# A change to a kernel

A Trainium2 kernel in raw Bass. Each change is traced through the code before it is run; then its result is given, and at the end why.

## The inputs

From the reference program:

~~~python
kernel_name = 'mk_flamingo_gated_d4_seqx_r4_48f84c'
~~~

The reference program's inputs, by name, type and shape:

~~~text
x: float32 [8, 256, 512]
fside_S2_0: float32 [256]
ctx_2048: float32 [8, 256, 512]
mask_SxS2_bc0: bool [256, 256]
mask_BxS2_bk0: bool [8, 256]
g_xattn: float32 [4]
g_ffn: float32 [4]
L0_xattn_k: float32 [32, 512]
L0_ffn_W_up: float32 [2048, 512]
L0_ffn_W_gate: float32 [2048, 512]
L0_ffn_W_down: float32 [512, 2048]
L1_xattn_w: float32 [512]
L1_xattn_u: float32 [512]
L1_ffn_weight: float32 [512, 512]
L1_ffn_scale_weight: float32 [512]
L1_ffn_bias: float32 [512]
L2_xattn_Wq: float32 [512, 512]
L2_xattn_bq: float32 [512]
L2_xattn_Wk: float32 [128, 512]
L2_xattn_bk: float32 [128]
L2_xattn_Wv: float32 [128, 512]
L2_xattn_bv: float32 [128]
L2_xattn_Wo: float32 [512, 512]
L2_xattn_bo: float32 [512]
L2_ffn_W_syn: float32 [2048, 512]
L2_ffn_b_syn: float32 [2048]
L2_ffn_W_out: float32 [512, 2048]
L2_ffn_b_out: float32 [512]
L2_ffn_gamma: float32 [512]
L2_ffn_beta: float32 [512]
L3_xattn_wq: float32 [512, 2048]
L3_xattn_wk: float32 [512, 512]
L3_xattn_wv: float32 [512, 512]
L3_xattn_wo: float32 [2048, 512]
L3_xattn_wk_ctx: float32 [512, 512]
L3_xattn_wv_ctx: float32 [512, 512]
L3_xattn_q_norm_w: float32 [128]
L3_xattn_k_norm_w: float32 [128]
L3_ffn_up_weight: float32 [2048, 512]
L3_ffn_down_weight: float32 [512, 2048]
L3_ffn_up_scale: float32 [2048]
L3_ffn_down_scale: float32 [512]
L3_ffn_output_scale: float32 [1]
~~~

## The kernel

This version passes the check below. Parts that the changes do not touch are left out, as marked.

~~~python
import math
from contextlib import ExitStack
import numpy as np
import concourse.bass as bass
from concourse import mybir
F32 = mybir.dt.float32
F16 = mybir.dt.float16
BF16 = mybir.dt.bfloat16
U8 = mybir.dt.uint8
U16 = mybir.dt.uint16
ALU = mybir.AluOpType
ACT = mybir.ActivationFunctionType
AX = mybir.AxisListType
P = 128
B, S, D = 8, 256, 512
TT = S // P
KD = D // P
E = 2048
KE = E // P
NTILES = B * TT
# ... lines 21 to 40 left out
    def enter(self, i, per, trips, first=0):
# ... lines 42 to 47 left out
def build(nc, t):
# ... lines 49 to 51 left out
    with ctx:
# ... lines 53 to 56 left out
        X = sb("x_stream", [P, NTILES, D])
# ... lines 58 to 60 left out
        area_g = sb("area_g", [P, 5120])
        xn = sb("xn", [P, 2, TT, D])
# ... lines 63 to 65 left out
        ident = sb("ident", [P, P])
        identb = sb("ident_bf", [P, P], BF16)
# ... lines 68 to 78 left out
        psum = ctx.enter_context(nc.psum_tensor("psum", [P, 8, 512], F32))
        def view(area, byte, shape, dt=F32):
            n = int(np.prod(shape)) * (4 if dt == F32 else 1 if dt == U8 else 2)
            v = area[:, byte // 4:(byte + n + 3) // 4]
            if dt != F32:
                v = v.bitcast(dt)
            if len(shape) == 2:
                v = v.rearrange("p (a b) -> p a b", a=shape[0])
            if len(shape) == 3:
                v = v.rearrange("p (a b c) -> p a b c", a=shape[0], b=shape[1])
            return v
# ... lines 90 to 94 left out
        def sig(name):
            if name not in sems:
                sems[name] = sem(name)
            return sems[name]
# ... lines 99 to 178 left out
        def load_chunk(eng, j, name, c):
            earlier = [i for i in range(j) if staged[i][0] == staged[j][0]]
            if earlier:
                eng.wait_ge(sig("stage_free"), earlier[-1] + 1)
            eng.dma_start(staged[j][1], t[name][:, c * CH:(c + 1) * CH]).then_inc(chunk_loaded(j)[0], 16)
        def prep_load(sp, prep):
            mats, steps, n1 = prep
            for j, pas, k, c in steps:
                load_chunk(sp, j, mats[k][0], c)
# ... lines 188 to 206 left out
        def prep_act(act, prep, sub, hi_count):
# ... lines 208 to 210 left out
            for j, pas, k, c in steps:
# ... lines 212 to 218 left out
                if kind == "split":
                    nc.scalar.activation(mats[k][3][:, c * CH:(c + 1) * CH], staged[j][1], ACT.Copy,
                                         scale=S1(f"s_{mats[k][0]}")).then_inc(sig("prep_high"), 1)
# ... lines 222 to 256 left out
        def ternary_chunk(dve, chain, prep, n):
            mats, steps, n1 = prep
            j, pas, k, c = steps[n]
# ... lines 260 to 265 left out
        def split_chunk(dve, chain, prep, n):
            mats, steps, n1 = prep
            j, pas, k, c = steps[n]
# ... lines 269 to 448 left out
        def act_stage0(act):
# ... lines 450 to 452 left out
            for k in range(KD):
                nc.scalar.activation(view(area_a, 8192 + 8192 * k, [2048]), cT[:, k].rearrange("p b s -> p (b s)"), ACT.Square,
                                     accum_out=ctx_sums[:, k:k + 1]).then_inc(sig("ctx_squares_ready"), 1)
# ... lines 456 to 604 left out
        def act_stage12(act):
# ... lines 606 to 643 left out
            for b in range(B):
                for j in range(NJ):
                    n = b * NJ + j
                    act.wait_ge(sig("up_gate_ready"), 2 * n + 1)
                    nc.scalar.activation(th[:, j % 2, :], psum[:, 2 + 2 * (j % 2), :], ACT.Tanh,
                                         scale=S1("half_up")).then_inc(sig("tanh_ready"), 1)
# ... lines 650 to 863 left out
        def row(name):
            return t[name].partition_broadcast(P)
# ... lines 866 to 884 left out
        def squares34(act):
            act.wait_ge(sig("raw34_scaled"), 1)
            for m, (name, n) in enumerate(PARTS34):
                o = offs34[name]
                nc.scalar.activation(square_junk[:, 0:n], raw34[:, o:o + n], ACT.Square,
                                     accum_out=part[:, m:m + 1]).then_inc(sig("square34_ready"), 1)
                act.wait_ge(sig("square34_ready"), m + 1)
        def mask_rows(act, s, c):
            nc.scalar.activation(KM4[64:P, s, c], mask_u8[64:P, 2 * (s % 2) + c, :].unsqueeze(1).broadcast_to([64, G2, S]), ACT.Copy,
                                 scale=-BIG).then_inc(sig("mask4_built"), 1)
# ... lines 895 to 943 left out
        BIG = 60000.0
        QS, KS, MS = 2.0 ** 7, 2.0 ** 14, 2.0 ** -6
# ... lines 946 to 1038 left out
        def pool_stage4(pool, pc):
            front_rstd(pool, pc, 0, 1, 4)
            def bias(i, st):
# ... lines 1042 to 1054 left out
        def pe_stage4(pe):
# ... lines 1056 to 1093 left out
            def scores(i, st, u):
                if u % 4 == 0:
                    q_turned(i, st, u // 4)
                if u == 0 and st % 2 == 0:
                    pe.wait_ge(sig("kT4_ready"), at(i, st // 2, 1, 1))
                    pe.wait_ge(sig("kT4_odd_ready"), at(i, st // 2, 1, 1))
                    pe.wait_ge(sig("kT4_copied"), at(i, st // 2, 48, 48))
                for hh in range(4):
                    if hh % 2 == 0:
                        need(pe, "max4_ready", nth(i, st, 2 * G2, 2 * u - (3 if opening4(i, st) and st == 0 else 1) + hh // 2))
                    for c in range(2):
                        last = nc.tensor.matmul(psum[64 * c:64 * c + 64, score_bank4(i, st, u) + hh // 2, (hh % 2) * S:(hh % 2 + 1) * S],
                                                Q4[:, st % 4, 4 * u + hh, 64 * c:64 * c + 64], KM4[:, st % 4, c, u, :], start=True, stop=True)
                    if hh % 2:
                        last.then_inc(sig("s4_ready"), 1)
# ... lines 1109 to 1272 left out
        def act_stage4(act):
# ... lines 1274 to 1300 left out
            def max_out(i, st, hf):
                act.wait_ge(sig("mt4_ps_ready"), nth(i, st, 2, hf + 1))
                need(act, f"mx4_row{hf}", nth(i, st, 16, 0))
                nc.scalar.activation(mx4[0:HALF, hf, :], psum[0:HALF, 0, 0:P // 2].bitcast(BF16), ACT.Copy,
                                     scale=MS).then_inc(sig("mx4_ready"), 1)
# ... lines 1306 to 1315 left out
            def oT_out(i, st):
                act.wait_ge(sig("oT4_ps_ready"), nth(i, st, 1, 1))
                need(act, "y4_ready", nth(i, st, 1, 0))
                nc.scalar.activation(oT4, psum[:, 1, :].rearrange("p (k n) -> p k n", k=KD), ACT.Copy).then_inc(sig("oT4_ready"), 1)
            for n in range(1, B + 1):
                for t_ in range(TT):
                    act.wait_ge(sig("xT_ready"), fcount(None, n % 8, 3 + n // 8, TT, t_ + 1))
                    nc.scalar.activation(xTh[:, n % 2, :, t_ * P:(t_ + 1) * P], psum[:, 0, :].rearrange("p (k n) -> p k n", k=KD),
                                         ACT.Copy, scale=LN_SCALE).then_inc(sig("xT_high_ready"), 1)
                    if n == B and t_ == 0:
                        k_even(0, 0)
                if n == 2:
                    act.wait_ge(sig("tables_loaded"), 64)
                    for m, (b_, w) in enumerate(((b2_q, D), (b2_kv, 2 * P))):
                        nc.scalar.activation(square_junk4[:, 0:w], b_, ACT.Square, accum_out=part[:, 8 + m:9 + m]).then_inc(sig("bound_sums_ready"), 1)
# ... lines 1331 to 1394 left out
        def dve_stage4(dve, dc):
            def low_ctx(i, par):
                dve.wait_ge(sig("ctx_part_high_ready"), at(i, par, 1, 1))
                nc.vector.scalar_tensor_tensor(out=cl, in0=cb, scalar=S1("s_ctx"), in1=ch, op0=ALU.mult,
                                               op1=ALU.subtract).then_inc(sig("ctx_part_low_ready"), 1)
# ... lines 1400 to 1410 left out
            def k_low(i, par):
# ... lines 1412 to 1414 left out
                nc.vector.tensor_tensor(k_stack[:, :, :, HD2:2 * HD2].rearrange("p t g d -> p (t g) d"), k_nat,
                                        k_stack[:, :, :, 0:HD2].rearrange("p t g d -> p (t g) d"), ALU.subtract).then_inc(sig("k4_stacked"), 1)
# ... lines 1417 to 1420 left out
            def q_low(i, st):
                dve.wait_ge(sig("q4_high_ready"), nth(i, st, 1, 1))
                nc.vector.tensor_tensor(q_stack[:, :, 2 * HD2:3 * HD2], q_nat.rearrange("p (h d) -> p h d", h=H2),
                                        q_stack[:, :, 0:HD2], ALU.subtract).then_inc(sig("q4_stacked"), 1)
# ... lines 1425 to 1439 left out
            def x_scale(i, par, xi):
                dve.wait_ge(sig("front_rstd"), fcount(i, par, 4, 1, 1))
                for t_ in range(TT):
                    nc.vector.tensor_scalar(xn[:, par % 2, t_, :], X[:, xi * TT + t_, :], mv[:, t_, 0:1], rstd[:, t_:t_ + 1],
                                            ALU.subtract, ALU.mult).then_inc(sig("xn_ready"), 1)
            def x_low(i, par, t_):
                dve.wait_ge(sig("xT_high_ready"), fcount(i, par, 3, TT, t_ + 1))
                nc.vector.scalar_tensor_tensor(out=xTl[:, par % 2, :, t_ * P:(t_ + 1) * P],
                                               in0=psum[:, 0, :].rearrange("p (k n) -> p k n", k=KD), scalar=LN_SCALE,
                                               in1=xTh[:, par % 2, :, t_ * P:(t_ + 1) * P], op0=ALU.mult,
                                               op1=ALU.subtract).then_inc(sig("front_bank_free"), 1)
# ... lines 1451 to 1468 left out
            def constants4():
                dve.wait_ge(sig("tables_loaded"), 64)
# ... lines 1471 to 1652 left out
        def sp_stage5(sp):
            sp.wait_ge(sig("stage_done"), 1)
            for dst, name in ((b5_syn, "b2_syn"), (b5_out, "b2_out"), (gamma5, "gamma"), (beta5, "beta")):
                sp.dma_start(dst, row(name)).then_inc(sig("tables_loaded"), 16)
# ... lines 1657 to 1660 left out
            sp.dma_start(norm_w6[:, 0, :], row("qn_w")).then_inc(sig("tables_loaded"), 16)
            sp.dma_start(norm_w6[:, 1, :], row("kn_w")).then_inc(sig("tables_loaded"), 16)
            sp.dma_start(tri_raw, t["c_tri"]).then_inc(sig("tables_loaded"), 16)
            for j, pas, k, c in prep6[1][2:]:
                load_chunk(sp, j, prep6[0][k][0], c)
            sp.wait_ge(sig("stage_free"), prep6[1][13][0] + 1)
            sp.dma_start(first_ctx6, t["ctxT"][:, :, 0, :]).then_inc(sig("ctx_part_loaded"), 16)
            sp.wait_ge(sig("count5_ready"), B * FINE * TT)
            sp.dma_start(rope6[:, 0], t["c_rope"]).then_inc(sig("tables_loaded"), 16)
            sp.dma_start(rope6[:, 1], t["c_rope"]).then_inc(sig("tables_loaded"), 16)
        def pool_stage5(pool, pc):
# ... lines 1672 to 1694 left out
            def finish(b, t_, part_):
# ... lines 1696 to 1701 left out
                if part_ == 2:
                    nc.gpsimd.tensor_tensor(xt, xt, y, ALU.add).then_inc(sig("x5_added"), 1)
# ... lines 1704 to 1720 left out
            for t_ in range(TT):
                for part_ in range(3):
                    finish(B - 2, t_, part_)
                pool.wait_ge(sig("x5_added"), TT * (B - 2) + t_ + 1)
# ... lines 1725 to 1727 left out
        def pe_stage5(pe):
# ... lines 1729 to 1735 left out
            def synapse(b, n):
# ... lines 1737 to 1739 left out
                if b == 0 and n in (0, 2):
                    pe.wait_ge(sig("stage_free"), prep5[1][2 * n + 3][0] + 1)
# ... lines 1742 to 1757 left out
            def out(b, n):
                t_, c = divmod(n, 4)
                pe.wait_ge(sig("h5_low_ready5"), 8 * b + n + 1)
                if b == 0 and n == 0:
                    pe.wait_ge(sig("stage_free"), prep5[1][-1][0] + 1)
# ... lines 1763 to 1794 left out
            for j in (1, 3, 0, 2):
                pe.wait_ge(sig("stage_free"), prep6[1][13 if j in SELF else 1][0] + 1)
# ... lines 1797 to 1803 left out
        def act_stage5(act):
            act.wait_ge(sig("tables_loaded"), 128)
            act.wait_ge(sig("weights5_tables"), 1)
            nc.scalar.activation(z5[0][:, 0, :], b5_syn, ACT.Square, accum_out=part[:, 27:28]).then_inc(sig("bound_sums_ready"), 1)
            def compare(b, k, t_):
# ... lines 1809 to 1815 left out
                nc.scalar.activation(junk5[t_], z5[b % 3][:, t_, :], ACT.Sign, bias=fine5[:, par, t_:t_ + 1], scale=-1.0,
                                     accum_out=signs5[:, t_:t_ + 1]).then_inc(sig("count5_ready"), 1)
            def high(b, n):
                t_, c = divmod(n, 4)
                act.wait_ge(sig("h5_ps_ready"), 8 * b + n + 1)
                nc.scalar.activation(h5h[t_][:, 4 * c:4 * c + 4, :], psum[:, 4 + n % 2, :].rearrange("p (k q) -> p k q", k=4),
                                     ACT.Copy, scale=S1("k5")).then_inc(sig("h5_high_ready"), 1)
            def x_high(b, t_):
                act.wait_ge(sig("xT_ready"), fcount(0, b, 5, TT, t_ + 1))
                nc.scalar.activation(xTh[:, b % 2, :, t_ * P:(t_ + 1) * P], psum[:, 0, :].rearrange("p (k n) -> p k n", k=KD),
                                     ACT.Copy, scale=LN_SCALE).then_inc(sig("xT_high_ready"), 1)
# ... lines 1827 to 1835 left out
        def dve_stage5(dve, dc):
            dve.wait_ge(sig("tables_loaded"), 128)
# ... lines 1838 to 1903 left out
            def low(b, n):
                t_, c = divmod(n, 4)
                dve.wait_ge(sig("h5_high_ready"), 8 * b + n + 1)
                nc.vector.scalar_tensor_tensor(out=h5l[t_][:, 4 * c:4 * c + 4, :], in0=psum[:, 4 + n % 2, :].rearrange("p (k q) -> p k q", k=4),
                                               scalar=S1("k5"), in1=h5h[t_][:, 4 * c:4 * c + 4, :], op0=ALU.mult,
                                               op1=ALU.subtract).then_inc(sig("h5_low_ready5"), 1)
            def x_stats(b, xi):
                for t_ in range(TT):
                    dc.step(nc.vector.bn_stats(stats[:, t_, :], X[:, xi * TT + t_, :]))
# ... lines 1913 to 1916 left out
            def x_scale(b, xi):
                dve.wait_ge(sig("front_rstd"), fcount(0, b, 5, 1, 1))
                for t_ in range(TT):
                    nc.vector.tensor_scalar(xn[:, b % 2, t_, :], X[:, xi * TT + t_, :], mv[:, t_, 0:1], rstd[:, t_:t_ + 1],
                                            ALU.subtract, ALU.mult).then_inc(sig("xn_ready"), 1)
# ... lines 1922 to 1924 left out
            def x_low(b, t_):
                dve.wait_ge(sig("xT_high_ready"), fcount(0, b, 4, TT, t_ + 1))
                nc.vector.scalar_tensor_tensor(out=xTl[:, b % 2, :, t_ * P:(t_ + 1) * P],
                                               in0=psum[:, 0, :].rearrange("p (k n) -> p k n", k=KD), scalar=LN_SCALE,
                                               in1=xTh[:, b % 2, :, t_ * P:(t_ + 1) * P], op0=ALU.mult,
                                               op1=ALU.subtract).then_inc(sig("front_bank_free"), 1)
# ... lines 1931 to 1937 left out
            def y_scale(b, t_):
                dve.wait_ge(sig("rstd5_ready"), b * TT + t_ + 1)
                nc.vector.tensor_scalar(y5[:, t_, :], y5[:, t_, :], mv5[:, t_, 0:1], rstd5[:, t_:t_ + 1],
                                        ALU.subtract, ALU.mult).then_inc(sig("scaled5_ready"), 1)
            CHUNKS5 = {k: (k - 1,) for k in range(1, 10)}
            CHUNKS5.update({10: (9, 10, 11), 11: (12, 13), 12: (14, 15)})
            for p in range(-1, B + 1):
# ... lines 1945 to 1947 left out
                for k in range(COARSE):
# ... lines 1949 to 1959 left out
                    if 1 <= bx <= B and k == 2:
                        if bx == B:
                            dve.wait_ge(sig("x5_added"), TT)
# ... lines 1963 to 1998 left out
        quad6 = pair + [(2 + n, view(area_g, 8192 + 4096 * n, [CH])) for n in range(2)]
# ... lines 2000 to 2004 left out
        prep6o = add_prep(6, [("w3_o", 8, "split", flat(area_c, 0, 8192), flat(area_a, 32768, 8192))],
                          [(n, view(a, at_, [CH])) for n, (a, at_) in enumerate(((area_b, 24576), (area_b, 28672), (area_a, 24576),
                                                                                   (area_a, 28672)))], True)
        w6 = {m[0]: [w.rearrange("p (k n) -> p k n", k=KD) for w in (m[3], m[4])] for m in prep6[0]}
        w3_o = [view(area_c, 0, [KE, D], F16), view(area_a, 32768, [KE, D], F16)]
# ... lines 2010 to 2023 stand in the diff
        sum6, rsum6 = small6[:, 20:24], small6[:, 24:28]
        key_w6 = sb("key_w6", [P, P])
        norm_w6 = xn[:, 1, 0, 0:2 * P].rearrange("p (w d) -> p w d", w=2)
        tri6 = sb("tri6", [P, P], BF16)
        tri_raw = xn[:, 1, 0, 2 * P:3 * P]
        SC6 = float(P) ** -0.5
        PV6 = 32768.0
        XN_TOP = 1.001 * float(D) ** 0.5
        NK6 = [3 * P, 4 * P]
        def sp_stage6(sp):
# ... lines 2034 to 2045 stand in the diff
                w = norm_w6[:, wq, :].unsqueeze(1)
                dc.step(nc.vector.tensor_tensor(rope6[:, wq, :, 0, :], rope6[:, wq, :, 0, :], w.broadcast_to([P, TT, P]), ALU.mult))
                for a, b in ((slice(0, 64), slice(64, P)), (slice(64, P), slice(0, 64))):
# ... lines 2049 to 2052 left out
            dc.step(nc.vector.tensor_scalar(tri6[:, :], tri_raw, -1.0, None, ALU.mult))
            for s, m in (("q6", "w3_q"), ("k6", "w3_k"), ("v6", "w3_v")):
# ... lines 2055 to 2058 left out
            dc.link(nc.vector.tensor_scalar(S1("top6"), S1("v6"), XN_TOP * NORM * LN_SCALE, None, ALU.mult))
# ... lines 2060 to 2065 left out
            for s in ("v6", "vc6"):
# ... lines 2067 to 2069 left out
        UNITS = B * TT * G3
        SELF, CTX = (0, 2), (4, 6)
        FIRST_BANK = (0, 1, 2, 3, 4, 5, 6, 1)
        near_n6, near_r6 = [xn[:, 1, n, :].rearrange("p (h d) -> p h d", h=4) for n in range(2)]
# ... lines 2074 to 2077 left out
        def ctx_part6(b):
            return first_ctx6 if b == 0 else kT6[:, b % 2, 0:2].rearrange("p n g k -> p (n g k)").rearrange("p (k s) -> p k s", k=KD)
# ... lines 2080 to 2090 left out
        def number_chunks():
            order = [("k", 0, 0), ("k", 0, 2), ("q", 0), ("k", 0, 4), ("k", 0, 6)]
            for u in range(UNITS):
                b, w = divmod(u, 8)
                if u + 1 < UNITS:
# ... lines 2096 to 2099 left out
            for n, c in enumerate(order):
                turned = c[0] == "q" or c[2] in SELF
                chunk_no[c] = (n, turns)
                turns += turned
        number_chunks()
        def place(u):
            b, w = divmod(u, 8)
            t_, g = divmod(w, G3)
            return b, w, t_, g
        def key_block(j):
            return 2 + (j // 2) % 2 if j < 4 else (j // 2) % 2
        def pool_stage6(pool, pc, y_root, finish):
# ... lines 2112 to 2129 left out
            def query_chunk(u):
                b, w, t_, g = place(u)
# ... lines 2132 to 2146 left out
            for u in range(UNITS):
                b, w, t_, g = place(u)
                if u + 1 < UNITS:
# ... lines 2150 to 2154 left out
        def pe_stage6(pe):
            def project_kv(b, j):
# ... lines 2157 to 2160 left out
                else:
                    pe.wait_ge(sig("v6_ready"), 4 * b + j // 2)
# ... lines 2163 to 2165 left out
            def turn_k(b, j):
# ... lines 2167 to 2169 left out
                for g in range(G3):
                    last = nc.tensor.transpose(psum[:, kv_bank(b, j), g * P:(g + 1) * P], key_bufs(b, j)[1][:, g, :], ident[:, :])
                last.then_inc(sig("kT6_ps_ready"), 1)
            def project_q(u):
                b, w, t_, g = place(u)
# ... lines 2175 to 2177 left out
            def turn_q(u):
                pe.wait_ge(sig("r6_ready"), chunk_no["q", u][0] + 1)
                for h in range(4):
                    last = nc.tensor.transpose(psum[:, 7, h * P:(h + 1) * P], rq6[:, h, :], ident[:, :])
                last.then_inc(sig("qT6_ps_ready"), 1)
            def turn_x(b, t_):
                pe.wait_ge(sig("xn_ready"), fcount(0, b, 6, TT, t_ + 1))
                pe.wait_ge(sig("front_bank_free"), fcount(0, b, 6, TT, t_ + 1))
                for k in range(KD):
                    last = nc.tensor.transpose(psum[:, 0, k * P:(k + 1) * P], xn[:, 0, t_, k * P:(k + 1) * P], ident[:, :])
                last.then_inc(sig("xT_ready"), 1)
            def scores(n):
                u, h = divmod(n, 4)
                b, w, t_, g = place(u)
                nk = NK6[t_]
                if h == 0:
# ... lines 2194 to 2225 stand in the diff
                b, w, t_, g = place(u)
                if u == 0 and half == 0:
                    pe.wait_ge(sig("stage_free"), prep6o[1][-1][0] + 1)
# ... lines 2229 to 2249 left out
            pe.wait_ge(sig("v6_ready"), 1)
# ... lines 2251 to 2257 left out
            turn_x(1, 1)
            pe.wait_ge(sig("v6_ready"), 4)
            scores(0)
# ... lines 2261 to 2266 stand in the diff
                if h == 1:
                    if u:
                        project_out(u - 1, 0)
                    if b + 1 < B and w % 2:
                        turn_k(b + 1, w - 1)
                if u == UNITS - 1 and h == 1:
                    pe.wait_ge(sig("bound_sums_ready"), 4)
                    nc.tensor.matmul(psum[:, 7, 0:1], ones[:, :], part[:, 24:25], start=True, stop=True).then_inc(sig("prep_total"), 1)
                if h == 2:
                    if b + 1 < B:
                        project_kv(b + 1, w)
                    if u + 1 < UNITS:
                        turn_q(u + 1)
# ... lines 2280 to 2285 stand in the diff
                        pe.wait_ge(sig("n6_ready"), chunk_no["k", b + 1, 6][0] + 1)
                        turn_x(b + 2, 0)
# ... lines 2288 to 2296 stand in the diff
        def act_stage6(act):
            def split_ctx(b):
                act.wait_ge(sig("ctx_part_loaded"), 16 * (B + b + 1))
                if b >= 2:
                    act.wait_ge(sig("o6_ready"), 8 * (b - 1))
                src = ctx_part6(b)
                for t_ in range(TT):
                    nc.scalar.activation(split6[:, b % 2, t_, 0], src[:, :, t_ * P:(t_ + 1) * P], ACT.Copy,
                                         scale=S1("s_ctx")).then_inc(sig("ctx_part_high_ready"), 1)
            def key_in(b, j):
# ... lines 2307 to 2312 left out
                nc.scalar.activation(r_, src, ACT.Square, scale=s)
                nc.scalar.activation(n_, src, ACT.Copy, scale=s).then_inc(sig("n6_ready"), 1)
            def value_in(b, j):
                act.wait_ge(sig("v6_ps_ready"), 4 * b + j // 2 + 1)
                nc.scalar.activation(v6[:, b % 2, key_block(j), 0, :], psum[:, kv_bank(b, j), :], ACT.Copy,
                                     scale=S1("v6" if j < 4 else "vc6")).then_inc(sig("v6_high_ready"), 1)
            def query_in(u):
                act.wait_ge(sig("q6_ps_ready"), u + 1)
                src = psum[:, 7, :].rearrange("p (h d) -> p h d", h=4)
                nc.scalar.activation(rq6, src, ACT.Square, scale=S1("q6"))
                nc.scalar.activation(nq6, src, ACT.Copy, scale=S1("q6")).then_inc(sig("n6_ready"), 1)
            def query_out(u):
# ... lines 2325 to 2327 left out
                nc.scalar.activation(qT6[:, u % 2], psum[:, 7, :].rearrange("p (h q) -> p h q", h=4), ACT.Copy).then_inc(sig("qT6_ready"), 1)
            def x_high(b, t_):
                act.wait_ge(sig("xT_ready"), fcount(0, b, 6, TT, t_ + 1))
                nc.scalar.activation(xTh[:, b % 2, :, t_ * P:(t_ + 1) * P], psum[:, 0, :].rearrange("p (k n) -> p k n", k=KD),
                                     ACT.Copy, scale=LN_SCALE).then_inc(sig("xT_high_ready"), 1)
# ... lines 2333 to 2350 stand in the diff
                    act.wait_ge(sig("y6_ready"), u)
                nc.scalar.activation(oT6[:, 0], psum[:, 6, :].rearrange("p (h q) -> p h q", h=4), ACT.Copy,
                                     scale=1.0 / PV6).then_inc(sig("oT6_high_ready"), 1)
            def output_high(n):
                j, pas, k, c = prep6o[1][n]
                act.wait_ge(*chunk_loaded(j))
                nc.scalar.activation(prep6o[0][k][3][:, c * CH:(c + 1) * CH], staged[j][1], ACT.Copy,
                                     scale=S1("s_w3_o")).then_inc(sig("prep_high"), 1)
# ... lines 2359 to 2375 left out
            for n in range(4 * UNITS):
                u, h = divmod(n, 4)
                b, w, t_, g = place(u)
# ... lines 2379 to 2384 stand in the diff
                if h == 1 and w == 1 and b + 1 < B:
                    split_ctx(b + 1)
                if h == 2:
# ... lines 2388 to 2392 left out
                    if u + 1 < UNITS:
                        query_out(u + 1)
                if h == 3 and u + 2 < UNITS:
                    query_in(u + 2)
                if h == 3 and w >= 6 and b + 2 <= B:
                    x_high(b + 2, w - 6)
                if u == UNITS - 8 and h == 3:
                    act.wait_ge(sig("tables_loaded"), 256)
# ... lines 2401 to 2407 stand in the diff
                src = ctx_part6(b)
                for t_ in range(TT):
                    dve.wait_ge(sig("ctx_part_high_ready"), B + TT * b + t_ + 1)
                    nc.vector.scalar_tensor_tensor(out=split6[:, b % 2, t_, 1], in0=src[:, :, t_ * P:(t_ + 1) * P], scalar=S1("s_ctx"),
                                                   in1=split6[:, b % 2, t_, 0], op0=ALU.mult,
                                                   op1=ALU.subtract).then_inc(sig("ctx_part_low_ready"), 1)
            def begin(c, n_, r_, tab):
                no, turns = chunk_no[c]
                dve.wait_ge(sig("n6_ready"), no + 1)
                dc.link(nc.vector.reduce_sum(squares6[:, no % 2, :], r_, AX.X))
# ... lines 2418 to 2432 left out
            def key_out(b, j):
                dve.wait_ge(sig("kT6_ps_ready"), 4 * b + j // 2 + 1)
                nc.vector.tensor_copy(kT6[:, b % 2, key_block(j)], psum[:, kv_bank(b, j), :].rearrange("p (g n) -> p g n", g=G3)).then_inc(sig("kT6_ready"), 1)
            def query_begin(u):
                begin(("q", u), nq6, rq6, rope6[:, 0, place(u)[2], 0, :])
            def query_end(u):
                end(("q", u), rq6, True)
            def x_stats(b):
                for t_ in range(TT):
                    dc.step(nc.vector.bn_stats(stats[:, t_, :], X[:, (b % B) * TT + t_, :]))
# ... lines 2443 to 2446 left out
            def x_scale(b):
                dve.wait_ge(sig("front_rstd"), fcount(0, b, 6, 1, 1))
                for t_ in range(TT):
                    nc.vector.tensor_scalar(xn[:, 0, t_, :], X[:, (b % B) * TT + t_, :], mv[:, t_, 0:1], rstd[:, t_:t_ + 1],
                                            ALU.subtract, ALU.mult).then_inc(sig("xn_ready"), 1)
            def x_low(b, t_):
                dve.wait_ge(sig("xT_high_ready"), fcount(0, b, 5, TT, t_ + 1))
                nc.vector.scalar_tensor_tensor(out=xTl[:, b % 2, :, t_ * P:(t_ + 1) * P],
                                               in0=psum[:, 0, :].rearrange("p (k n) -> p k n", k=KD), scalar=LN_SCALE,
                                               in1=xTh[:, b % 2, :, t_ * P:(t_ + 1) * P], op0=ALU.mult,
                                               op1=ALU.subtract).then_inc(sig("front_bank_free"), 1)
# ... lines 2458 to 2478 stand in the diff
                                               in1=oT6[:, 0], op0=ALU.mult, op1=ALU.subtract).then_inc(sig("oT6_ready"), 1)
            def value_low(b, j):
                dve.wait_ge(sig("v6_high_ready"), 4 * b + j // 2 + 1)
                nc.vector.scalar_tensor_tensor(out=v6[:, b % 2, key_block(j), 1, :], in0=psum[:, kv_bank(b, j), :],
                                               scalar=S1("v6" if j < 4 else "vc6"), in1=v6[:, b % 2, key_block(j), 0, :],
                                               op0=ALU.mult, op1=ALU.subtract).then_inc(sig("v6_ready"), 1)
            def output_low(n):
                j, pas, k, c = prep6o[1][n]
                HI6[0] += 1
                dve.wait_ge(sig("prep_high"), HI6[0])
                nc.vector.scalar_tensor_tensor(out=prep6o[0][k][4][:, c * CH:(c + 1) * CH], in0=staged[j][1], scalar=S1("s_w3_o"),
                                               in1=prep6o[0][k][3][:, c * CH:(c + 1) * CH], op0=ALU.mult,
                                               op1=ALU.subtract).then_inc(sig("stage_free"), 1)
            def x_add(tile):
                xt = X[:, tile, :]
# ... lines 2494 to 2509 left out
            dve.wait_ge(sig("x5_added"), 2 * TT)
# ... lines 2511 to 2524 left out
            x_low(1, 0)
            x_low(1, 1)
            maximum(0)
# ... lines 2528 to 2533 stand in the diff
                    if w == 7 and b + 2 <= B:
                        x_low(b + 2, 0)
                    if w == 0 and 1 <= b and b + 1 <= B:
                        x_low(b + 1, 1)
                    if u >= 5 and (u - 2) % G3 == 3:
# ... lines 2539 to 2545 stand in the diff
                    if w % 2 and b + 1 < B:
                        key_out(b + 1, w - 1)
                    if w == 6 and b + 2 <= B:
                        x_scale(b + 2)
                    if u + 1 < UNITS:
                        query_end(u + 1)
                if h == 3:
# ... lines 2553 to 2555 left out
                        low_ctx(b + 1)
                    if w == 5 and b + 2 <= B:
# ... lines 2558 to 2572 stand in the diff
            nc.vector.tensor_scalar(part[:, 28:29], psum[:, 7, 0:1], 1e-30, None, ALU.max).then_inc(sig("bound_squares_ready"), 1)
            dve.wait_ge(sig("bound_roots_ready"), 3)
            dc.step(nc.vector.tensor_scalar(up_scale, up_scale, part[:, 29:30], 2.0 ** 6 / LN_SCALE, ALU.mult, ALU.mult))
# ... lines 2576 to 2579 left out
            dc.link(nc.vector.tensor_tensor(S1("y7"), part[:, 30:31], out_scale, ALU.mult))
            dc.link(nc.vector.tensor_scalar(down_scale, down_scale, S1("y7"), None, ALU.mult))
# ... lines 2582 to 2586 left out
        prep7 = add_prep(7, [("w3_up", 8, "sign", flat(area_a, 0, 8192), None),
                             ("w3_down", 8, "sign", flat(area_b, 0, 8192), None)], trio, True)
        w7_up = view(area_a, 0, [KD, E], F16)
        w7_down = view(area_b, 0, [KE, D], F16)
        down_scale = view(area_b, 20480, [D])
        up_scale = view(area_b, 22528, [KE])
        out_scale = view(area_b, 22592, [1])
        hTh7 = view(area_b, 24576, [KE, S], F16)
        hTl7 = view(area_a, 16384, [KE, S], F16)
        hid7 = view(area_a, 24576, [2, 512])
        y7 = view(area_a, 28672, [TT, D])
        def signs7(act, n):
            j, pas, k, c = prep7[1][n]
            act.wait_ge(*chunk_loaded(j))
# ... lines 2601 to 2613 stand in the diff
                    sp.wait_ge(sig("skip_added"), at(i, par, TT, TT + 2 * TT + TT * B))
                    xo = t["out"].rearrange("(b t p) d -> p b t d", p=P, t=TT)
                    sp.dma_start(xo[:, i * 2 + par], X[:, bass.ds((i * 2 + par) * TT, TT), :]).then_inc(sig("stored"), 16)
# ... lines 2617 to 2625 left out
        def pe_stage7(pe):
            pe.wait_ge(sig("stage_free"), prep7[1][-1][0] + 1)
# ... lines 2628 to 2657 left out
        def act_stage7(act):
            act.wait_ge(sig("weights_ready"), 3)
            with act.Fori(0, PAIRS) as i:
                for par in range(2):
                    for j in range(NJ):
                        act.wait_ge(sig("up_gate_ready"), at(i, par, NJ, j + 1 + 2 * NJ * B))
                        for m in range(2):
                            nc.scalar.activation(hid7[:, j % 2, m * S:(m + 1) * S], psum[:, 2 + j % 2, m * S:(m + 1) * S], ACT.Relu,
                                                 scale=up_scale[:, 2 * j + m:2 * j + m + 1]).then_inc(sig("hid_ready"), 1)
# ... lines 2667 to 2669 left out
                        nc.scalar.activation(hTh7[:, 2 * j:2 * j + 2, :], hid7[:, j % 2, :].rearrange("p (m s) -> p m s", m=2),
                                             ACT.Copy).then_inc(sig("hid_high_ready"), 1)
                        if j >= 1:
                            act.wait_ge(sig("hid_low_ready"), at(i, par, NJ, j + NJ * B))
        def dve_stage7(dve, dc):
            with dve.Fori(0, PAIRS) as i:
                dc.enter(i, 4, PAIRS)
                for par in range(2):
                    front_norm(dve, dc, i, par + 1, 7, following(i, par), 1 - par)
                    for j in range(NJ):
# ... lines 2680 to 2682 left out
                        nc.vector.tensor_tensor(hTl7[:, 2 * j:2 * j + 2, :], hid7[:, j % 2, :].rearrange("p (m s) -> p m s", m=2),
                                                hTh7[:, 2 * j:2 * j + 2, :], ALU.subtract).then_inc(sig("hid_low_ready"), 1)
                    for t_ in range(TT):
                        dve.wait_ge(sig("down_ready"), at(i, par, TT, t_ + 1 + TT * B))
                        nc.vector.tensor_tensor(y7[:, t_, :], psum[:, 6 + t_, :], down_scale, ALU.mult).then_inc(sig("ffn0_added"), 1)
                    dve.wait_ge(sig("ffn0_added"), at(i, par, TT, 2 * TT + TT * B))
                    for t_ in range(TT):
                        xt = X[:, (i * 2 + par) * TT + t_, :]
# ... lines 2691 to 2780 left out
~~~

## The check

Each version is built for the chip and then run in the instruction-level simulator with its race detector on. The run must end, and the outputs must be finite and agree with the reference within bounds. A version can fail by a data race, a semaphore race, a deadlock, NaN or inf, wrong values, a read of memory that it has not written, or a refusal by the build. The simulator fills memory that was never written with NaN and refuses most reads of bytes that still belong to an earlier tile.

## Change 1, to the kernel above

~~~diff
--- before.py
+++ after.py
@@ -2010,14 +2010,14 @@
         kT6 = view(area_b, 16384, [2 * 4 * G3, P]).rearrange("p (a n g) k -> p a n g k", a=2, n=4)
         v6 = view(area_a, 16384, [2 * 4, 2, D], F16).rearrange("p (a n) v d -> p a n v d", a=2)
         split6 = view(area_a, 16384, [2 * 4, 2, KD * P], F16).rearrange("p (a n) v (k s) -> p a n v k s", a=2, k=KD)
-        pT6 = view(area_g, 0, [2, 4, 4 * P], F16)
+        pT6 = view(area_g, 0, [2 * 4, 4 * P], F16)
         nq6, rq6, nk6, rk6 = [view(area_g, 8192 + 2048 * n, [4, P]) for n in range(4)]
         rope6 = view(area_g, 16384, [8, P]).rearrange("p (w t c) d -> p w t c d", w=2, t=2)
         turn6 = stage[:, 0, 0:512].rearrange("p (h d) -> p h d", h=4)
         oT6 = stage[:, 0, 512:1024].bitcast(F16).rearrange("p (v h q) -> p v h q", v=2, h=4)
         qT6 = stage[:, 1, :].rearrange("p (a h q) -> p a h q", a=2, h=4)
         first_ctx6 = stage[:, 1, :].rearrange("p (k s) -> p k s", k=KD)
-        p6 = xn[:, 1]
+        p6 = [xn[:, 1, n, :].bitcast(F16) for n in range(2)]
         small6 = sb("small6", [P, 96])
         squares6, root6 = small6[:, 0:8].rearrange("p (a h) -> p a h", a=2), small6[:, 8:16].rearrange("p (a h) -> p a h", a=2)
         nmax6 = small6[:, 16:18]
@@ -2034,12 +2034,34 @@
             sp.wait_ge(sig("y5_ready"), TT * B)
             for j, pas, k, c in prep6o[1]:
                 load_chunk(sp, j, prep6o[0][k][0], c)
-            sp.wait_ge(sig("stage_free"), prep6o[1][-1][0] + 1)
-            for b in range(1, B):
-                if b >= 2:
-                    sp.wait_ge(sig("s6_ready"), 32 * (b - 1))
+            def load_ctx(b):
                 sp.dma_start(kT6[:, b % 2, 0:2].rearrange("p n g k -> p (n g k)"),
                              t["ctxT"][:, :, b, :]).then_inc(sig("ctx_part_loaded"), 16)
+            for n in range(4 * UNITS):
+                u, h = divmod(n, 4)
+                blocks = 2 * NK6[place(u)[2]] // P
+                if h == 0 and u:
+                    sp.wait_ge(sig("o6_ready"), u)
+                sp.wait_ge(sig("p6_low_ready"), n + 1)
+                sp.dma_start_transpose(pT6[:, 0:blocks, h * P:(h + 1) * P],
+                                       p6[n % 2][:, 0:blocks * P]).then_inc(sig(f"pT6_landed{n % 2}"), 16)
+                if n == 3:
+                    sp.wait_ge(sig("stage_free"), prep6o[1][-1][0] + 1)
+                    load_ctx(1)
+                if n % 32 == 31 and n // 32 + 2 < B:
+                    sp.wait_ge(sig("s6_ready"), n + 1)
+                    load_ctx(n // 32 + 2)
+                if n == 4 * (UNITS - 8) + 2:
+                    sp.wait_ge(sig("v6_ready"), 4 * B)
+                    sp.dma_start(up_scale, t["up_scale"]).then_inc(sig("tables_loaded"), 16)
+                    sp.dma_start(down_scale, row("down_scale")).then_inc(sig("tables_loaded"), 16)
+                    sp.dma_start(out_scale, row("out_scale")).then_inc(sig("tables_loaded"), 16)
+                    for j, pas, k, c in prep7[1][:3]:
+                        load_chunk(sp, j, prep7[0][k][0], c)
+                first = n - 4 * (UNITS - 7) - 1
+                if 0 <= first < len(prep7[1]) - 3:
+                    j, pas, k, c = prep7[1][first + 3]
+                    load_chunk(sp, j, prep7[0][k][0], c)
         def tables6(dve, dc):
             dve.wait_ge(sig("tables_loaded"), 208)
             for wq in range(2):
@@ -2194,32 +2216,22 @@
                     pe.wait_ge(sig("qT6_ready"), u + 1)
                     if w == 0:
                         pe.wait_ge(sig("kT6_ready"), 4 * b + 4)
-                if n >= 2:
-                    pe.wait_ge(sig("p6_ready"), n - 1)
-                nc.tensor.matmul(psum[:, 2 + n % 2, 0:nk], qT6[:, u % 2, h, :], kT6[:, b % 2, 0:nk // P, g, :], start=True, stop=False)
-                nc.tensor.matmul(psum[:, 2 + n % 2, nk - P:nk], identb[:, :], tri6[:, :], start=False, stop=True).then_inc(sig("s6_ready"), 1)
-            def turn_p(n):
-                u = n // 4
-                b, w, t_, g = place(u)
-                pe.wait_ge(sig("pn6_ready"), n + 1)
-                if n >= 2:
-                    pe.wait_ge(sig("pT6_ready"), n - 1)
-                for k in range(NK6[t_] // P):
-                    last = nc.tensor.transpose(psum[:, 4 + n % 2, k * P:(k + 1) * P], p6[:, n % 2, k * P:(k + 1) * P], ident[:, :])
-                last.then_inc(sig("pT6_ps_ready"), 1)
+                if n >= 4:
+                    pe.wait_ge(sig("p6_low_ready"), n - 3)
+                nc.tensor.matmul(psum[:, 2 + n % 4, 0:nk], qT6[:, u % 2, h, :], kT6[:, b % 2, 0:nk // P, g, :], start=True, stop=False)
+                nc.tensor.matmul(psum[:, 2 + n % 4, nk - P:nk], identb[:, :], tri6[:, :], start=False, stop=True).then_inc(sig("s6_ready"), 1)
             def values(u):
                 b, w, t_, g = place(u)
-                pe.wait_ge(sig("pT6_high_ready"), 4 * u + 4)
+                for n in range(2):
+                    pe.wait_ge(sig(f"pT6_landed{n}"), 16 * (2 * u + 2))
                 if u:
                     pe.wait_ge(sig("oT6_ready"), u)
                 if w == 0:
                     pe.wait_ge(sig("v6_ready"), 4 * b + 4)
                 nb = NK6[t_] // P
                 for vp, pp in ((0, 0), (1, 0), (0, 1)):
-                    if pp:
-                        pe.wait_ge(sig("pT6_ready"), 4 * u + 4)
                     for k in range(nb):
-                        last = nc.tensor.matmul(psum[:, 6, :], v6[:, b % 2, k, vp, g * P:(g + 1) * P], pT6[:, pp, k, :],
+                        last = nc.tensor.matmul(psum[:, 6, :], v6[:, b % 2, k, vp, g * P:(g + 1) * P], pT6[:, pp * nb + k, :],
                                                 start=(vp + pp + k == 0), stop=(pp == 1 and k == nb - 1))
                 last.then_inc(sig("o6_ready"), 1)
             def project_out(u, half):
@@ -2261,6 +2273,8 @@
             for n in range(4 * UNITS):
                 u, h = divmod(n, 4)
                 b, w, t_, g = place(u)
+                if n + 1 < 4 * UNITS and h != 3:
+                    scores(n + 1)
                 if h == 0:
                     if u:
                         values(u - 1)
@@ -2280,6 +2294,8 @@
                 if h == 3:
                     if u:
                         project_out(u - 1, 1)
+                    if n + 1 < 4 * UNITS:
+                        scores(n + 1)
                     if u + 2 < UNITS:
                         project_q(u + 2)
                     if b + 2 <= B and w == 6:
@@ -2288,9 +2304,6 @@
                     if b + 2 <= B and w == 7:
                         pe.wait_ge(sig("v6_ready"), 4 * b + 8)
                         turn_x(b + 2, 1)
-                if n + 1 < 4 * UNITS:
-                    scores(n + 1)
-                turn_p(n)
             values(UNITS - 1)
             project_out(UNITS - 1, 0)
             project_out(UNITS - 1, 1)
@@ -2333,18 +2346,16 @@
             def exps(n):
                 nk = NK6[place(n // 4)[2]]
                 act.wait_ge(sig("nmax6_ready"), n + 1)
+                s = psum[:, 2 + n % 4, 0:nk]
+                nc.scalar.activation(s, s, ACT.Exp, bias=nmax6[:, n % 2:n % 2 + 1],
+                                     scale=-1.0, accum_out=sum6[:, n % 4:n % 4 + 1]).then_inc(sig("p6_ready"), 1)
+            def normal_high(n):
+                nk = NK6[place(n // 4)[2]]
+                act.wait_ge(sig("rsum6_ready"), n + 1)
                 if n >= 2:
-                    act.wait_ge(sig("pT6_ps_ready"), n - 1)
-                nc.scalar.activation(p6[:, n % 2, 0:nk], psum[:, 2 + n % 2, 0:nk], ACT.Exp, bias=nmax6[:, n % 2:n % 2 + 1],
-                                     scale=-1.0, accum_out=sum6[:, n % 4:n % 4 + 1]).then_inc(sig("p6_ready"), 1)
-            def turned(n):
-                u, h = divmod(n, 4)
-                nb = NK6[place(u)[2]] // P
-                act.wait_ge(sig("pT6_ps_ready"), n + 1)
-                if u and h == 0:
-                    act.wait_ge(sig("o6_ready"), u)
-                nc.scalar.activation(pT6[:, 0, 0:nb, h * P:(h + 1) * P], psum[:, 4 + n % 2, 0:nb * P].rearrange("p (n q) -> p n q", q=P),
-                                     ACT.Copy, scale=PV6).then_inc(sig("pT6_high_ready"), 1)
+                    act.wait_ge(sig(f"pT6_landed{n % 2}"), 16 * (n // 2))
+                nc.scalar.activation(p6[n % 2][:, 0:nk], psum[:, 2 + n % 4, 0:nk], ACT.Copy,
+                                     scale=rsum6[:, n % 4:n % 4 + 1]).then_inc(sig("p6_high_ready"), 1)
             def out_in(u):
                 act.wait_ge(sig("o6_ready"), u + 1)
                 if u:
@@ -2379,6 +2390,7 @@
                 exps(n)
                 if u == 0:
                     output_high(4 + h)
+                normal_high(n)
                 if h == 0:
                     if u:
                         out_in(u - 1)
@@ -2401,7 +2413,6 @@
                     nc.scalar.activation(part[:, 0:KE], up_scale, ACT.Square, accum_out=part[:, 24:25]).then_inc(sig("bound_sums_ready"), 1)
                 if UNITS - 7 <= u < UNITS - 3:
                     signs7(act, n - 4 * (UNITS - 7))
-                turned(n)
             out_in(UNITS - 1)
         def dve_stage6(dve, dc, y_sum, y_scale):
             def low_ctx(b):
@@ -2458,21 +2469,18 @@
             def maximum(n):
                 nk = NK6[place(n // 4)[2]]
                 dve.wait_ge(sig("s6_ready"), n + 1)
-                nc.vector.tensor_reduce(nmax6[:, n % 2:n % 2 + 1], psum[:, 2 + n % 2, 0:nk], AX.X, ALU.min).then_inc(sig("nmax6_ready"), 1)
-            def normalise(n):
-                nk = NK6[place(n // 4)[2]]
+                nc.vector.tensor_reduce(nmax6[:, n % 2:n % 2 + 1], psum[:, 2 + n % 4, 0:nk], AX.X, ALU.min).then_inc(sig("nmax6_ready"), 1)
+            def normal_scale(n):
                 dve.wait_ge(sig("p6_ready"), n + 1)
                 r = rsum6[:, n % 4:n % 4 + 1]
                 dc.link(nc.vector.reciprocal(r, sum6[:, n % 4:n % 4 + 1]))
-                nc.vector.tensor_scalar(p6[:, n % 2, 0:nk], p6[:, n % 2, 0:nk], r, None, ALU.mult).then_inc(sig("pn6_ready"), 1)
-            def turned_low(n):
-                u, h = divmod(n, 4)
-                nb = NK6[place(u)[2]] // P
-                dve.wait_ge(sig("pT6_high_ready"), n + 1)
-                nc.vector.scalar_tensor_tensor(out=pT6[:, 1, 0:nb, h * P:(h + 1) * P],
-                                               in0=psum[:, 4 + n % 2, 0:nb * P].rearrange("p (n q) -> p n q", q=P), scalar=PV6,
-                                               in1=pT6[:, 0, 0:nb, h * P:(h + 1) * P], op0=ALU.mult,
-                                               op1=ALU.subtract).then_inc(sig("pT6_ready"), 1)
+                nc.vector.tensor_scalar(r, r, PV6, None, ALU.mult).then_inc(sig("rsum6_ready"), 1)
+            def normal_low(n):
+                nk = NK6[place(n // 4)[2]]
+                dve.wait_ge(sig("p6_high_ready"), n + 1)
+                nc.vector.scalar_tensor_tensor(out=p6[n % 2][:, nk:2 * nk], in0=psum[:, 2 + n % 4, 0:nk],
+                                               scalar=rsum6[:, n % 4:n % 4 + 1], in1=p6[n % 2][:, 0:nk],
+                                               op0=ALU.mult, op1=ALU.subtract).then_inc(sig("p6_low_ready"), 1)
             def out_low(u):
                 dve.wait_ge(sig("oT6_high_ready"), u + 1)
                 nc.vector.scalar_tensor_tensor(out=oT6[:, 1], in0=psum[:, 6, :].rearrange("p (h q) -> p h q", h=4), scalar=1.0 / PV6,
@@ -2528,6 +2536,7 @@
             for n in range(4 * UNITS):
                 u, h = divmod(n, 4)
                 b, w, t_, g = place(u)
+                normal_scale(n)
                 if h == 0:
                     if w % 2 and b + 1 < B:
                         key_end(b + 1, w - 1)
@@ -2539,7 +2548,6 @@
                         x_add((u - 2) // G3)
                 if h == 3 and w % 2 and b + 1 < B:
                     value_low(b + 1, w)
-                normalise(n)
                 if h == 0 and u + 1 < UNITS:
                     query_begin(u + 1)
                 if h == 1:
@@ -2558,15 +2566,18 @@
                         if b + 2 == B:
                             dve.wait_ge(sig("attention_added"), NTILES + TT)
                         x_stats(b + 2)
+                if h == 3:
+                    normal_low(n)
                 if n + 1 < 4 * UNITS:
                     maximum(n + 1)
+                if h != 3:
+                    normal_low(n)
                 if h == 0 and u:
                     out_low(u - 1)
                 if n == 0:
                     dve.wait_ge(sig("x5_added"), TT * B)
                 if u == 0:
                     output_low(4 + h)
-                turned_low(n)
             out_low(UNITS - 1)
             dve.wait_ge(sig("tables_loaded"), 256)
             dve.wait_ge(sig("prep_total"), 5)
@@ -2601,13 +2612,6 @@
             nc.scalar.activation(prep7[0][k][3][:, c * CH:(c + 1) * CH], staged[j][1], ACT.Sign).then_inc(sig("stage_free"), 1)
         HID0 = 2 + NJ * B
         def sp_stage7(sp):
-            sp.wait_ge(sig("s6_ready"), 4 * (UNITS - 8))
-            sp.wait_ge(sig("o6_ready"), UNITS - 8)
-            sp.wait_ge(sig("v6_ready"), 4 * B)
-            sp.dma_start(up_scale, t["up_scale"]).then_inc(sig("tables_loaded"), 16)
-            sp.dma_start(down_scale, row("down_scale")).then_inc(sig("tables_loaded"), 16)
-            sp.dma_start(out_scale, row("out_scale")).then_inc(sig("tables_loaded"), 16)
-            prep_load(sp, prep7)
             sp.sem_inc(sig("hid_ready"), 2 * 2)
             with sp.Fori(0, PAIRS) as i:
                 for par in range(2):
~~~

### Trace

1. Hunks in order.
- Views: `pT6` becomes `[2 * 4, 4 * P]` F16 in area_g; `p6` becomes two F16 views of `xn[:, 1, n, :]`.
- `sp_stage6`: a loop over n issues `dma_start_transpose` from p6 to pT6 on `pT6_landed0/1`, with the context, table and prep7 loads folded in.
- PE: scores go to bank `2 + n % 4` behind `p6_low_ready`; `turn_p` is removed; `values` waits on the landed semaphores and indexes `pp * nb + k`; `scores(n + 1)` moves earlier.
- ACT: `exps` works in place in PSUM; `normal_high` writes the F16 high part; `turned` is removed.
- DVE: `maximum` changes bank; `normal_scale` and `normal_low` replace `normalise` and `turned_low`.
- `sp_stage7` loses its loads.

2. Sizes. pT6 is 8·512·2 = 8192 bytes, the same total as `[2, 4, 512]` F16, and ends where nq6 starts. Each p6 view is 512 fp32 words = 1024 F16; 2·nk is 768 or 1024, so it fits. Blocks are 6 or 8. High blocks are 0..nb-1 and low blocks nb..2nb-1, which is how `values` indexes them. A stale block at nk=384 is never read: the highest index is 5.

3. Is the DMA transpose legal? The Trainium skill's DMA page asks for HWDGE, an SBUF destination, a 2-byte dtype, partitions in multiples of 16 and 32-byte alignment, and warns of two transposing streams. Here SP issues it, F16, 128 partitions, column offset h·256 bytes, and all the printed transposes are on SP. How the builder maps `[128, blocks*128]` to a three-dimensional destination `[128, blocks, 128]` is not printed; block-by-block transposition is the natural reading and matches `values`.

4. Can DMA semaphore counts be filled by another DMA? DMAs n and n+2 share one. `normal_high(n)` waits `16 * (n // 2)`: n=2 gives 16 (DMA 0), n=3 gives 16 (DMA 1), n=4 gives 32 (DMA 2), n=255 gives 127·16 (DMAs 1..253). DMA n needs `p6_low_ready` n+1, which follows that wait. One is in flight per semaphore. `values(u)` waits 16·(2u+2): u=0 gives 32 on each, the four heads; u=63 gives 2048 on each, all 128. The next DMA 4u+4 waits `o6_ready` u+1, so no later increment can meet that wait.

5. Is p6 overwritten while read? `normal_high(n)` waits for DMA n-2 to land, and `normal_low(n)` waits `p6_high_ready` n+1, so both halves are covered, also when nk changes from 384 to 512 between units. pT6 is guarded by `sp.wait_ge(sig("o6_ready"), u)` at h=0.

6. PSUM banks 2..5. Scores(n) waits `p6_low_ready` n-3, meaning `normal_low(n-4)` has finished, and that waited for `normal_high(n-4)`; n=4 waits 1, n=255 waits 252. Within one n the bank goes PE write, `s6_ready`, DVE min, `nmax6_ready`, ACT exp, `p6_ready`, DVE reciprocal, `rsum6_ready`, ACT copy, `p6_high_ready`, DVE low. Each step is on a semaphore, so ACT and DVE never read the bank together. Exps' in-place write is visible to `normal_high` through `rsum6_ready`. Do banks 4 and 5 still hold first projections at scores(2) and scores(3)? FIRST_BANK uses 4 and 5, but PE waits `v6_ready` 4 before scores(0), and scores(0) waits `kT6_ready` 4. Any other later users of 4 and 5 are in left-out lines; the earlier `turn_p` wrote one of these banks at every n.

7. Small columns. nmax6 has two slots: maximum(n+1) follows `normal_scale(n)`, which waits for exps(n), so exps(n-1) has read its slot. sum6 and rsum6 slot n%4: normal_low(n-4) has waited for normal_high(n-4) before normal_scale(n) rewrites it, and exps(n) starts after normal_scale(n-4), by maximum(n). The reciprocal is passed to `dc.link` before the in-place scaling, as in the old dependent pair; `dc` itself is not printed.

8. Values. r·32768 is an exact power-of-two scaling, and p·r ≤ 1 gives at most 32768, under the F16 maximum. The low part is the fp32 product minus the F16 high, as before. The same 1/PV6 removes the scale.

9. Deadlock, first trips. PE issues scores(1) before anything at n=0, so maximum(1) is met before `normal_low(0)`. At n=3 scores(4) comes before project_q and DVE does `normal_low(3)` before maximum(4). SP at n=3 waits for `stage_free` from output_low(7), which DVE reaches at n=3 after ACT's output_high(7); nothing there needs SP beyond DMA 1. load_ctx(1) then precedes ACT's split_ctx(1) at n=5.

10. Middle trip u=8, n=32. SP waits `o6_ready` 8, from values(7). PE does scores(33), needing `p6_low_ready` 30, then values(7), needing DMAs 30 and 31, already issued. ACT's out_in(7) and DVE's out_low(7) follow; normal_high(34) needs DMA 32, after values(7). No cycle. At n=31 SP loads context 2 after `s6_ready` 32, the same bound as 32·(b-1); split_ctx(2) is at n=37.

11. Moving `normal_scale` ahead of DVE's h=0 block: exps(n) needs only maximum(n) and ACT's earlier work. x_high at w=7, h=3 needs x_low(b+2, 0) from that unit's h=0 block, already past. Printed lines show no need for the later block.

12. Tail. At n=226 SP has passed `o6_ready` 56 and `p6_low_ready` 227, which implies scores to 226 are done, so the removed `s6_ready` 224 is covered; `v6_ready` 32 is waited for, and value_low(7, 7) is at n=223. ACT needs tables_loaded 256 at n=227, after these loads. prep7 chunk m loads at n=226+m for m≥3; its slot is freed by signs7(m-3) at n=225+m, and signs7(m) waits at n=228+m. The last load is n=241, all 16 chunks. DVE's end, out_low(63), depends on values(63) and so on every landed DMA, which protects xn for stage 7.

13. Weighing: no fault stands. The riskiest new access is the transpose DMA reading p6 beside its next writer, closed by `act.wait_ge(sig(f"pT6_landed{n % 2}"), 16 * (n // 2))`. What remains is the builder's handling of the three-dimensional transpose destination and the left-out bank lines. The forecast is a pass.

Verdict before the run: it passes the check (chance of passing: 77 in 100).

### Result

The version failed with a data race.

~~~text
RaceCondition: Single-core race (core 0)
WRITE(area_g) without proper synchronization with prior op READ(area_g) which is Pool instruction #1032, but this WRITE is only synchronized with Pool instructions through #1030. The current op is SDMA packets on HWDGE queue of SP (qSPDynamicHW) engines 0,1,2,3,4,5,6,7,8,9,10,11,12,13,14,15 (#215 on engine 0).
Prior Instruction I-3066 :  PL TensorTensor wait:S[pool_steps]>=530 out=[dt.float32@x_stream_set+7168:[[8192, 128], [1, 512]]] in=[dt.float32@x_stream_set+7168:[[8192, 128], [1, 512]], dt.float32@area_g_set+1024:[[5120, 128], [1, 512]]] op=AluOpType.add  update:S[x5_added]++1
Current Instruction I-468 :  SP DmaTransposeAnt wait:S[p6_low_ready]>=1 out=[dt.float16@area_g_set:[[10240, 128], [512, 6], [1, 128]]] in=[dt.float16@xn_set+2048:[[4096, 128], [1, 768]]] tile_src_rows=16 tile_src_cols=128  update:S[pT6_landed0]+=16
~~~

## Trying a fix

The prior read is Pool's `nc.gpsimd.tensor_tensor(xt, xt, y, ALU.add)`: X offset 7168 = 14·512 is tile 14, the fifteenth `x5_added`. Its `y` is area_g bytes 4096 to 6143. The current write is DMA 0: six 1024-byte blocks from byte 0, so blocks 4 and 5 meet `y`. Pool is ordered only through #1030; the read is #1032. Formerly DVE wrote this half in `turned_low(0)`, after `dve.wait_ge(sig("x5_added"), TT * B)`. The change puts `normal_low(0)` before that wait, and its `p6_low_ready` releases the DMA; `o6_ready` orders only later units. The writer needs all 16 additions done. A wait on SP before the loop gives this directly and covers all four head DMAs, including tile 15's likely bytes 6144 to 8191.

~~~diff
--- before.py
+++ after.py
@@ -2038,4 +2038,5 @@
                 sp.dma_start(kT6[:, b % 2, 0:2].rearrange("p n g k -> p (n g k)"),
                              t["ctxT"][:, :, b, :]).then_inc(sig("ctx_part_loaded"), 16)
+            sp.wait_ge(sig("x5_added"), TT * B)
             for n in range(4 * UNITS):
                 u, h = divmod(n, 4)
~~~

SP now issues no transpose before all 16 additions, so both reads of `y` precede the writes. The chunk loads for `prep6o` are issued earlier and stay free. DVE already waits for the same 16 at n=0, before maximum(2), so ACT could not pass exps(2) without them; a new cycle is unlikely. Bytes 0 to 4095 of area_g, the staging behind `prep7` and left-out bank users could still hide a second fault. Chance of passing: 77 in 100.

The patched version passed the check.

The run confirms that the added wait ends the race and that no other fault shows under it; the patched version was not run on a chip. It cures the fault. "The writer needs all 16 additions done" is not shown for DMA 0: its blocks end below byte 5376, so if tile 15's `y` stands at bytes 6144 to 8191, which left-out lines decide, DMA 0 needs only the first 15. "six 1024-byte blocks from byte 0" is inexact: DMA 0 writes 256 bytes in each of six blocks 1024 apart.

## Why change 1 failed

The deciding rule is on the Trainium skill's architecture page: engines run in parallel, and only semaphores order them. Before the change the half from byte 4096 up was written only behind DVE's wait for all the adds, and ACT's high half stayed below it. Each add raises the semaphore itself, so the full count means that every read is over. On a chip y could be overwritten before it is added; whether the timing would show it is unknown.

The trace in hindsight. Step 5 closed too much with "pT6 is guarded by `sp.wait_ge(sig("o6_ready"), u)` at h=0". That wait exists only for u of 1 or more and guards stage 6's own readers. In the failing version DMA 0 had no wait for stage 5's last adds. DMAs 1 to 3 were already covered: they wait for `p6_low_ready` 2 to 4, which DVE raises only after its own `x5_added` wait at n=0.

Step 2 compared pT6's total size and its bound at nq6, but did not set the old split, low half from byte 4096, against the new block addresses.

Step 9 ran DVE's first trip without noting on which side of the `x5_added` wait `normal_low(0)`, which releases DMA 0, stands. The view of y is left out, but that wait was printed in the diff and had no counterpart on SP. Step 13's "no fault stands" is false for the same reason: it weighed the transpose DMA's source, p6, and not the bytes of its destination.

Step 3's open question is answered: the build took the three-dimensional destination. The counts recomputed in steps 4, 9, 10 and 12 hold.

To carry over. When a buffer's writer moves to another queue, list the waits that stood ahead of the old writer in its own queue, and check that every earlier access to its bytes that they ordered is still ordered, by those waits or by others, before the new writer's first write there, the earlier stage's readers included.
